# A change to a kernel

A Trainium2 kernel in Tile for eight cores. Each change is traced through the code before it is run; then its result is given, and at the end why.

## The inputs

From the reference program:

~~~python
kernel_name = 'mk_adaln_d1_jaxref_r4_c55e5d'
_drawn_inputs = setup_float32
def setup_float32(seed: int=0):
    np.random.seed(seed)
    _w = jnp.asarray
    def _L0_attn_setup():
        import jax, jax.numpy as jnp
        import numpy as np
        B, T = (4, 512)
        D_MODEL = 256
        N_HEADS = 8
        HEAD_DIM = 64
        KV_LRANK = 64
        def _orthogonalize_per_head(w):
            chunks = w.reshape(N_HEADS, HEAD_DIM, D_MODEL)
            def ns(m):
                A = m @ m.T
                Bm = 1.5 * jnp.eye(HEAD_DIM, dtype=m.dtype) - 0.5 * A
                return Bm @ m
            return jax.vmap(ns)(chunks).reshape(w.shape)
        key = jax.random.key(0)
        ks = jax.random.split(key, 6)
        def lin(k, out_dim, in_dim):
            bound = 1.0 / np.sqrt(in_dim)
            return jax.random.uniform(k, (out_dim, in_dim), jnp.float32, -bound, bound)
        Wq = _orthogonalize_per_head(lin(ks[0], N_HEADS * HEAD_DIM, D_MODEL))
        return {'x': jax.random.normal(ks[1], (B, T, D_MODEL), jnp.float32), 'Wq': Wq, 'Wkv_down': lin(ks[2], KV_LRANK, D_MODEL), 'Wk_up': lin(ks[3], N_HEADS * HEAD_DIM, KV_LRANK), 'Wv_up': lin(ks[4], N_HEADS * HEAD_DIM, KV_LRANK), 'Wo': lin(ks[5], D_MODEL, N_HEADS * HEAD_DIM)}
    _L0_attn_in = _L0_attn_setup()
    def _L0_ffn_setup():
        import jax, jax.numpy as jnp
        import numpy as np
        R = 64
        key = jax.random.key(0)
        k1, k2, k3 = jax.random.split(key, 3)
        B, S, D_IN, D_OUT = (8, 1024, 256, 256)
        x = jax.random.normal(k1, (B, S, D_IN), dtype=jnp.float32)
        weight = jax.random.normal(k2, (D_OUT, D_IN), dtype=jnp.float32) * (1.0 / np.sqrt(D_IN))
        disha = jax.random.normal(k3, (R, D_OUT), dtype=jnp.float32) * 0.01
        return {'x': x, 'weight': weight, 'disha': disha}
    _L0_ffn_in = _L0_ffn_setup()
    _L0_c = _w((lambda *s: np.random.randn(*s).astype(np.float32) * 0.05)(16, 256))
    _L0_wmod = _w((lambda *s: np.random.randn(*s).astype(np.float32) * 0.05)(256, 6 * 256) * 256 ** (-0.5))
    _d = {'L0_attn_x': _L0_attn_in['x'], 'L0_attn_Wq': _L0_attn_in['Wq'], 'L0_attn_Wkv_down': _L0_attn_in['Wkv_down'], 'L0_attn_Wk_up': _L0_attn_in['Wk_up'], 'L0_attn_Wv_up': _L0_attn_in['Wv_up'], 'L0_attn_Wo': _L0_attn_in['Wo'], 'L0_ffn_weight': _L0_ffn_in['weight'], 'L0_ffn_disha': _L0_ffn_in['disha'], 'L0_c': _L0_c, 'L0_wmod': _L0_wmod}
    _x0 = _d['L0_attn_x']
    _d['L0_attn_x'] = jax.random.normal(jax.random.fold_in(jax.random.key(0), 1), (16, 1024, 256), dtype=_x0.dtype)
    del _x0
    return _d
def setup_float32(seed=0):
    import zlib
    import numpy as np
    out = dict(_drawn_inputs(seed))
    spreads = {}
    factors = {'L0_attn_Wq': 8.0,
     'L0_attn_Wkv_down': 8.0,
     'L0_attn_Wk_up': 8.0,
     'L0_attn_Wv_up': 8.0,
     'L0_attn_Wo': 8.0,
     'L0_ffn_weight': 5.997,
     'L0_ffn_disha': 37.496}
    for name, (base, spread) in spreads.items():
        noise = np.random.default_rng([zlib.crc32(name.encode()), seed]).standard_normal(out[name].shape)
        drawn = base * np.exp(spread * noise) if base else spread * noise
        out[name] = jnp.asarray(drawn.astype(out[name].dtype))
    for name, factor in factors.items():
        out[name] = (out[name] * factor).astype(out[name].dtype)
    return out
def setup_inputs():
    return {k: jnp.asarray(v).astype(jnp.bfloat16) for k, v in setup_float32(0).items()}
~~~

## The kernel

This version passes the check below.

~~~python
import concourse.tile as tile
from concourse import bass, mybir
from concourse.libnrt import (
    PhysicalAddress,
    get_dma_mask_from_physical,
    logical_to_physical_core_id,
)
from concourse.masks import make_identity
F32 = mybir.dt.float32
F16 = mybir.dt.float16
BF = mybir.dt.bfloat16
ACT = mybir.ActivationFunctionType
ALU = mybir.AluOpType
AX = mybir.AxisListType
ENG = mybir.EngineType
N_B = 2
EPS = 1e-5
def input_shard_spec():
    eight = ("core_a", "core_b", "hbm")
    return {
        "L0_attn_x": (eight, None, None),
        "L0_c": (eight, None),
    }
def kernel(tc, ins, outs):
    nc = tc.nc
    x = ins["L0_attn_x"]
    out = outs[0]
    with (
        tc.sbuf_pool(name="const", bufs=1) as const,
        tc.sbuf_pool(name="work", bufs=2) as work,
        tc.psum_pool(name="mx", bufs=2) as mxp,
        tc.psum_pool(name="sp", bufs=1) as sp,
        tc.psum_pool(name="acc", bufs=2) as accp,
    ):
        _body(tc, nc, ins, x, out, const, work, mxp, sp, accp)
def _body(tc, nc, ins, x, out, const, work, mxp, sp, accp):
    V, S, G, T = nc.vector, nc.scalar, nc.gpsimd, nc.tensor
    def ring():
        return mxp.tile([128, 2, 512], F32, tag="mx", name="mx")
    def acc(shape, dt=F32):
        return accp.tile(shape, dt, tag="acc", name="acc")
    xs = [const.tile([128, 4, 256], BF, name=f"x_{f}") for f in range(4)]
    def load_x(f):
        b, qh = divmod(f, 2)
        nc.sync.dma_start(
            xs[f][:],
            x[b, qh * 512 : (qh + 1) * 512, :].rearrange("(p t) d -> p t d", t=4),
        )
    cT = const.tile([128, 2, N_B], BF, name="cT")
    with nc.allow_non_contiguous_dma(reason="512 values of c, transposed"):
        for b in range(N_B):
            nc.scalar.dma_start(
                cT[:, :, b], ins["L0_c"][b, :].rearrange("(k p) -> p k", p=128)
            )
    S.preload_act_table_set("natural_log_exp_and_others")
    load_x(0)
    load_x(1)
    wd = const.tile([64, 256], BF, name="wd")
    nc.sync.dma_start(wd[:], ins["L0_attn_Wkv_down"][:, :])
    wmod = const.tile([128, 2, 1536], BF, name="wmod")
    wmod_v = ins["L0_wmod"].rearrange("(k p) n -> p k n", p=128)
    nc.sync.dma_start(wmod[:, :, 0:512], wmod_v[:, :, 0:512])
    wq = const.tile([128, 4, 256], BF, name="wq")
    nc.sync.dma_start(wq[:], ins["L0_attn_Wq"].rearrange("(k p) n -> p k n", p=128))
    wk = const.tile([128, 4, 64], BF, name="wk")
    nc.sync.dma_start(wk[:], ins["L0_attn_Wk_up"].rearrange("(k p) n -> p k n", p=128))
    load_x(2)
    load_x(3)
    nc.sync.dma_start(wmod[:, :, 512:1536], wmod_v[:, :, 512:1536])
    wo = const.tile([128, 2, 512], BF, name="wo")
    nc.sync.dma_start(wo[:], ins["L0_attn_Wo"].rearrange("(k p) n -> p k n", p=128))
    wv = const.tile([128, 4, 64], BF, name="wv")
    nc.sync.dma_start(wv[:], ins["L0_attn_Wv_up"].rearrange("(k p) n -> p k n", p=128))
    wf = const.tile([128, 2, 256], BF, name="wf")
    nc.sync.dma_start(wf[:], ins["L0_ffn_weight"].rearrange("(k p) n -> p k n", p=128))
    dish = const.tile([128, 256], BF, name="dish")
    for i in range(2):
        nc.sync.dma_start(dish[i * 64 : (i + 1) * 64, :], ins["L0_ffn_disha"][:, :])
    idf = const.tile([128, 128], F32, name="idf")
    make_identity(nc, idf[:])
    id16 = const.tile([128, 128], F16, name="id16")
    G.tensor_copy(id16[:], idf[:])
    idb = const.tile([128, 128], BF, name="idb")
    G.tensor_copy(idb[:], idf[:])
    ones = const.tile([128, 128], F16, name="ones")
    G.memset(ones[:], 0.0)
    G.memset(ones[0:1, :], 16.0)
    G.memset(ones[64:65, :], 16.0)
    N_M = 3
    mrow = []
    m16 = []
    for i in range(N_M):
        t = const.tile([128, 512], F16, name=f"mrow{i}")
        G.memset(t[:], 0.0)
        mrow.append(t)
        t = const.tile([128, 32], F16, name=f"m16_{i}")
        G.memset(t[:], 0.0)
        m16.append(t)
    def stats(src, mv, k):
        st = work.tile([128, 6], F32, tag="bnst", name="bnst", bufs=4)
        V.bn_stats(st[:], src)
        V.bn_aggr(mv[:, k, :], st[:])
    def rstd_of(mv, rs, ks):
        ln = work.tile([128, 8], F32, tag="lnv", name="lnv")
        S.activation(ln[:, ks], mv[:, ks, 1], ACT.Ln, bias=eps_t[:, 0:1])
        S.activation(rs[:, ks], ln[:, ks], ACT.Exp, scale=-0.5)
    eps_t = const.tile([128, 1], F32, name="eps_t")
    V.memset(eps_t[:], EPS)
    xn = [None, None]
    lnst = {}
    def ln1_stats(b, half):
        if half == 0:
            mv = work.tile([128, 8, 2], F32, tag="mv1", name="mv1")
            rs = work.tile([128, 8], F32, tag="rs1", name="rs1")
            nb = work.tile([128, 8], F32, tag="nb1", name="nb1")
            lnst[b] = mv, rs, nb
            xn[b] = work.tile([128, 8, 256], F16, tag="xn", name="xn", bufs=1)
        mv, rs, nb = lnst[b]
        for k in range(half * 4, half * 4 + 4):
            stats(xs[b * 2 + half][:, k % 4, :], mv, k)
        ks = slice(half * 4, half * 4 + 4)
        rstd_of(mv, rs, ks)
        V.scalar_tensor_tensor(
            nb[:, ks], mv[:, ks, 0], -1.0, rs[:, ks], ALU.mult, ALU.mult
        )
    def ln1_norm(b, half, on_act):
        mv, rs, nb = lnst[b]
        for i in range(4):
            k = half * 4 + i
            src = xs[b * 2 + half][:, i, :]
            if i in on_act:
                S.activation(
                    xn[b][:, k, :], src, ACT.Identity,
                    scale=rs[:, k : k + 1], bias=nb[:, k : k + 1],
                )
            else:
                V.tensor_scalar(
                    xn[b][:, k, :], src, mv[:, k, 0:1], rs[:, k : k + 1],
                    ALU.subtract, ALU.mult,
                )
    sil = const.tile([128, 2, N_B], F32, name="sil")
    sil_b = const.tile([128, 3, 2, N_B], BF, name="sil_b")
    modT = const.tile([128, 4, 2, N_B], F32, name="modT")
    gate = const.tile([128, 2, N_B, 256], F32, name="gate")
    def silu_c():
        cf = work.tile([128, 2, N_B], F32, tag="cf", name="cf", bufs=1)
        V.tensor_copy(cf[:], cT[:])
        e = work.tile([128, 2, N_B], F32, tag="ce", name="ce", bufs=1)
        V.tensor_scalar_max(e[:], cf[:], -80.0)
        S.activation(e[:], e[:], ACT.Exp, scale=-1.0)
        V.tensor_scalar_add(e[:], e[:], 1.0)
        V.reciprocal(e[:], e[:])
        V.tensor_mul(sil[:], cf[:], e[:])
        rem = work.tile([128, 2, N_B], F32, tag="crem", name="crem", bufs=1)
        V.tensor_copy(sil_b[:, 0], sil[:])
        V.tensor_sub(rem[:], sil[:], sil_b[:, 0])
        V.tensor_copy(sil_b[:, 1], rem[:])
        V.tensor_sub(rem[:], rem[:], sil_b[:, 1])
        V.tensor_copy(sil_b[:, 2], rem[:])
        G.tensor_copy(rep[:], sil_b[:].unsqueeze(4).to_broadcast([128, 3, 2, N_B, 128]))
    rep = work.tile([128, 3, 2, N_B, 128], BF, tag="x1b", name="silrep", bufs=1)
    def modulation_T(js):
        ps = acc([128, 2, 2, N_B])
        for i, j in enumerate(js):
            blk = (0, 1, 3, 4)[j]
            for c in range(2):
                n = 0
                for k in range(2):
                    for s in range(2):
                        T.matmul(
                            ps[:, i, c, :],
                            lhsT=wmod[:, k, blk * 256 + c * 128 : blk * 256 + (c + 1) * 128],
                            rhs=sil_b[:, s, k, :],
                            start=n == 0, stop=n == 3,
                        )
                        n += 1
        for i, j in enumerate(js):
            V.tensor_scalar_add(modT[:, j], ps[:, i], float(j % 2))
    def gates(b):
        ps = acc([128, 2, 256])
        for j, blk in enumerate((2, 5)):
            n = 0
            for k in range(2):
                for s in range(3):
                    T.matmul(
                        ps[:, j, :], lhsT=rep[:, s, k, b, :],
                        rhs=wmod[:, k, blk * 256 : (blk + 1) * 256],
                        start=n == 0, stop=n == 5,
                    )
                    n += 1
        g = work.tile([128, 2, 256], F32, tag="x1T", name="graw", bufs=1)
        S.copy(g[:], ps[:])
        pos = work.tile([128, 2, 256], F32, tag="oT", name="gpos")
        neg = work.tile([128, 2, 256], F32, tag="oT", name="gneg")
        G.tensor_scalar_max(pos[:], g[:], 0.25)
        G.tensor_scalar_min(neg[:], g[:], -0.25)
        G.tensor_scalar(g[:], g[:], 0.0, None, ALU.is_ge)
        G.tensor_sub(pos[:], pos[:], neg[:])
        G.tensor_mul(pos[:], pos[:], g[:])
        G.tensor_add(gate[:, :, b, :], pos[:], neg[:])
    wdT = const.tile([128, 2, 128], F16, name="wdT")
    A = const.tile([128, 2, 4, 2, 64], F16, name="A")
    Bg = [const.tile([128, 4, 256], F16, name=f"Bg{b}") for b in range(N_B)]
    sbrow = [const.tile([128, 256], F32, name=f"sbrow{b}") for b in range(N_B)]
    avg = const.tile([128, 128], F32, name="avg")
    G.memset(avg[:], 1.0 / 256.0)
    W2g = [const.tile([128, 2, 256], F16, name=f"W2g{b}") for b in range(N_B)]
    def weights_q():
        ps = acc([128, 2, 64], BF)
        for k in range(2):
            T.transpose(ps[:, k, :], wd[:, k * 128 : (k + 1) * 128], idb[0:64, 0:64])
        for i in range(2):
            S.copy(wdT[:, :, i * 64 : (i + 1) * 64], ps[:])
        pa = ring()
        for h in range(2):
            for c in range(2):
                for p in range(4):
                    T.matmul(
                        pa[:, h, c * 256 + p * 64 : c * 256 + (p + 1) * 64],
                        lhsT=wq[h * 64 : (h + 1) * 64, p, c * 128 : (c + 1) * 128],
                        rhs=wk[h * 64 : (h + 1) * 64, p, :],
                        start=True, stop=True,
                    )
        for h in range(2):
            S.mul(
                A[:, :, :, h, :],
                pa[:, h, :].rearrange("d (c p r) -> d c p r", c=2, p=4),
                0.125,
            )
    woT = const.tile([128, 4, 256], BF, name="woT")
    W2 = const.tile([128, 2, 256], F32, name="W2")
    Bw = {}
    def w_oT(half):
        ps = acc([128, 2, 256], BF)
        for j in range(2):
            for o in range(2):
                T.transpose(
                    ps[:, j, o * 128 : (o + 1) * 128],
                    wo[:, o, (half * 2 + j) * 128 : (half * 2 + j + 1) * 128],
                    idb[:],
                )
        S.copy(woT[:, half * 2 : half * 2 + 2, :], ps[:])
    def w_2():
        ps = acc([128, 2, 256], BF)
        for c in range(2):
            for o in range(2):
                T.transpose(
                    ps[:, c, o * 128 : (o + 1) * 128],
                    wf[:, o, c * 128 : (c + 1) * 128], idb[:],
                )
        S.copy(W2[:], ps[:])
        G.tensor_tensor(
            W2[:], W2[:], dish[:].unsqueeze(1).to_broadcast([128, 2, 256]), ALU.add
        )
    def w_B(half):
        if half == 0:
            Bw[0] = const.tile([128, 4, 256], F16, name="Bw")
        pb = acc([128, 2, 256])
        for j in range(2):
            p = half * 2 + j
            for h in range(2):
                hs = slice(h * 64, (h + 1) * 64)
                T.matmul(
                    pb[hs, j, :],
                    lhsT=wv[hs, p, :], rhs=woT[hs, p, :], start=True, stop=True,
                )
        S.copy(Bw[0][:, half * 2 : half * 2 + 2, :], pb[:])
    def w_Bg(b):
        for half in range(2):
            hs = slice(half * 2, half * 2 + 2)
            G.tensor_tensor(
                Bg[b][:, hs], Bw[0][:, hs],
                gate[:, 0, b, :].unsqueeze(1).to_broadcast([128, 2, 256]), ALU.mult,
            )
    wg_ = {}
    def w_f0(b):
        wg = work.tile([128, 2, 256], F32, tag="x1h", name="wg", bufs=1)
        wg_[b] = wg
        G.tensor_tensor(
            wg[:], W2[:],
            gate[:, 1, b, :].unsqueeze(1).to_broadcast([128, 2, 256]), ALU.mult,
        )
        w16 = work.tile([128, 2, 256], F16, tag="w16", name="w16", bufs=1)
        G.tensor_copy(w16[:], wg[:])
        rep2 = work.tile([128, 2, 128], F16, tag="sbrep", name="sbrep", bufs=1)
        G.tensor_copy(rep2[:], modT[:, 2, :, b].unsqueeze(2).to_broadcast([128, 2, 128]))
        for c in range(2):
            G.tensor_scalar(
                wg[:, c, :], wg[:, c, :], modT[:, 3, c, b : b + 1], None, ALU.mult
            )
        wg_[b] = wg, w16, rep2
    def w_f1(b):
        wg, w16, rep2 = wg_[b]
        ps = acc([128, 2, 256])
        for c in range(2):
            T.matmul(
                ps[:, 0, :], lhsT=rep2[:, c, :], rhs=w16[:, c, :],
                start=c == 0, stop=c == 1,
            )
        for c in range(2):
            T.matmul(
                ps[:, 1, :], lhsT=avg[:], rhs=wg[:, c, :], start=c == 0, stop=c == 1
            )
        S.copy(sbrow[b][:], ps[:, 0, :])
        cm = work.tile([128, 256], F32, tag="cm", name="cm", bufs=1)
        S.copy(cm[:], ps[:, 1, :])
        G.tensor_tensor(
            W2g[b][:], wg[:], cm[:].unsqueeze(1).to_broadcast([128, 2, 256]), ALU.subtract
        )
    hT, latd, lat16, latn = {}, {}, {}, {}
    def prep_hT(b, half):
        if half == 0:
            hT[b] = work.tile([128, 2, 1024], F16, tag="hT", name="hT")
        ps = acc([128, 2, 512], F16)
        for c in range(2):
            for k in range(4):
                T.transpose(
                    ps[:, c, k * 128 : (k + 1) * 128],
                    xn[b][:, half * 4 + k, c * 128 : (c + 1) * 128], id16[:],
                )
        for c in range(2):
            o = hT[b][:, c, half * 512 : (half + 1) * 512]
            if c == 0:
                V.tensor_scalar(
                    o, ps[:, c], modT[:, 1, c, b : b + 1], modT[:, 0, c, b : b + 1],
                    ALU.mult, ALU.add,
                )
            else:
                S.activation(
                    o, ps[:, c], ACT.Identity,
                    scale=modT[:, 1, c, b : b + 1], bias=modT[:, 0, c, b : b + 1],
                )
    lf = {}
    def prep_lat(b, th):
        if th == 0:
            lat16[b] = work.tile([128, 1024], F16, tag="lat16", name="lat16")
            lf[b] = work.tile([128, 1024], F32, tag="x1", name="lf")
        sl = slice(th * 512, (th + 1) * 512)
        ps = acc([128, 512])
        for c in range(2):
            T.matmul(
                ps[:], lhsT=wdT[:, c, :], rhs=hT[b][:, c, sl], start=c == 0, stop=c == 1
            )
        if b == 0:
            V.tensor_scalar_mul(lat16[b][:, sl], ps[:], 1.0 / 16.0)
        else:
            S.mul(lat16[b][:, sl], ps[:], 1.0 / 16.0)
        S.copy(lf[b][:, sl], ps[:])
    def prep_diff(b):
        d = work.tile([128, 1024], F16, tag="latd", name="latd")
        latd[b] = d
        eff = work.tile([128, 128], F32, tag="eff", name="eff", bufs=1)
        for c in range(8):
            sl = slice(c * 128, (c + 1) * 128)
            if c == 0:
                G.tensor_copy(d[:, sl], lf[b][:, sl])
                G.tensor_copy(eff[:], d[:, sl])
                continue
            G.tensor_sub(d[:, sl], lf[b][:, sl], eff[:])
            if c < 7:
                G.tensor_add(eff[:], eff[:], d[:, sl])
    def prep_latn(b):
        ln = work.tile([128, 8, 65], F16, tag="latn", name="latn")
        latn[b] = ln
        ps = acc([128, 8, 64])
        for k in range(8):
            for c in range(2):
                T.matmul(
                    ps[:, k, :], lhsT=hT[b][:, c, k * 128 : (k + 1) * 128],
                    rhs=wdT[:, c, 0:64], start=c == 0, stop=c == 1,
                )
        G.memset(ln[:, :, 64:65], 1.0)
        S.copy(ln[:, :, 0:64], ps[:])
    units = [(b, qh, p) for b in range(N_B) for qh in range(2) for p in range(4)]
    NU = len(units)
    qT, mp, P, O = {}, {}, {}, {}
    On = {}
    mt = {}
    HS = (slice(0, 64), slice(64, 128))
    def q_proj(u):
        b, qh, p = units[u]
        ps = acc([128, 512])
        for c in range(2):
            T.matmul(
                ps[:], lhsT=A[:, c, p, :, :].rearrange("d h r -> d (h r)"),
                rhs=hT[b][:, c, qh * 512 : (qh + 1) * 512],
                start=c == 0, stop=c == 1,
            )
        q = work.tile([128, 512], F16, tag="qT", name="qT", bufs=8)
        S.copy(q[:], ps[:])
        qT[u] = q
    def max_mm(u, i, h):
        b, qh, p = units[u]
        t, kh = i // 2, i % 2
        if (u, i) not in mt:
            mt[(u, i)] = mxp.tile([128, 2, 512], F32, tag="mx", name="mx")
        T.matmul(
            mt[(u, i)][:, h, :], lhsT=qT[u][HS[h], t * 128 : (t + 1) * 128],
            rhs=lat16[b][HS[h], kh * 512 : (kh + 1) * 512], start=True, stop=True,
        )
    def max_red(u, i):
        t, kh = i // 2, i % 2
        if i == 0:
            mp[u] = work.tile([128, 2, 2, 4], F32, tag="mp", name="mp", bufs=3)
        V.tensor_reduce(mp[u][:, kh, :, t], mt.pop((u, i))[:], AX.X, ALU.max, negate=True)
    def max_out(u):
        m = m16[u % N_M]
        V.tensor_tensor(
            m[:].rearrange("p (t e) -> p e t", e=8)[:, 0:2],
            mp[u][:, 0], mp[u][:, 1], ALU.min,
        )
        mT = work.tile([128, 32], F16, tag="mT", name="mT", bufs=3)
        V.transpose(mT[:], m[:])
        for h in range(2):
            nc.sync.dma_start(
                mrow[u % N_M][h * 64 : h * 64 + 1, :].rearrange(
                    "o (n i) -> o n i", n=16
                ),
                mT[:].rearrange("(n e) i -> e n i", e=8)[h],
            )
    def m_add(u, h):
        T.matmul(
            sbank[h][:], lhsT=ones[HS[h], :], rhs=mrow[u % N_M][HS[h], :],
            start=True, stop=False, skip_group_check=True,
        )
    sbank = [sp.tile([128, 512], F32, name=f"sbank{h}") for h in range(2)]
    def st_mm(u, c, h):
        b, qh, p = units[u]
        hs = HS[h]
        if c == 0:
            if h == 0:
                P[u] = work.tile([128, 8, 2, 512], F16, tag="P", name="P", bufs=2)
        T.matmul(
            sbank[h][:].rearrange("k (b t i) -> k b t i", b=4, t=4),
            lhsT=latd[b][hs, c * 128 : (c + 1) * 128],
            rhs=qT[u][hs, :].rearrange("r (t b i) -> r b t i", t=4, b=4),
            start=False, stop=True, skip_group_check=True,
        )
    def st_exp(u, c, h):
        S.activation(
            P[u][:, c, h, :].rearrange("k (t b i) -> k b t i", t=4, b=4),
            sbank[h][:].rearrange("k (b t i) -> k b t i", b=4, t=4), ACT.Exp,
        )
    def p_tile(u, ks, c, h, t):
        return P[u][ks, c, h, t * 128 : (t + 1) * 128]
    def av_mm(u, half, ts):
        b, qh, p = units[u]
        if half == 0 and 0 in ts:
            O[u] = [acc([128, 4, 65]) for h in range(2)]
        for t in ts:
            for c in range(8):
                for h in (half, 1 - half):
                    ks = HS[h ^ half]
                    T.matmul(
                        O[u][h][:, t, :], lhsT=p_tile(u, ks, c, h, t),
                        rhs=latn[b][ks, c, :],
                        start=half == 0 and c == 0 and t == 0,
                        stop=half == 1 and c == 7, skip_group_check=True,
                    )
    def av_stream(u, cs):
        b, qh, p = units[u]
        if 0 in cs:
            O[u] = [acc([128, 4, 65]) for h in range(2)]
        for c in cs:
            for h in range(2):
                for t in range(4):
                    T.matmul(
                        O[u][h][:, t, :], lhsT=p_tile(u, slice(0, 128), c, h, t),
                        rhs=latn[b][:, c, :],
                        start=c == 0 and t == 0, stop=c == 7, skip_group_check=True,
                    )
    of_ = {}
    def o_copy(u, h):
        if h == 0:
            of_[u] = work.tile([128, 2, 4, 65], F32, tag="of", name="of")
        S.copy(of_[u][:, h], O[u][h][:])
    def o_norm(u):
        b, qh, p = units[u]
        if p == 0:
            On[(b, qh)] = work.tile([128, 4, 8, 64], F16, tag="On", name="On")
        rc = work.tile([128, 2, 4], F32, tag="rc", name="rc")
        V.reciprocal(rc[:], of_[u][:, :, :, 64])
        for h in range(2):
            G.tensor_tensor(
                On[(b, qh)][:, :, p * 2 + h, :], of_[u][:, h, :, 0:64],
                rc[:, h].unsqueeze(2).to_broadcast([128, 4, 64]), ALU.mult,
            )
    def o_last(u):
        b, qh, p = units[u]
        rc = work.tile([128, 2, 4], F32, tag="rc", name="rc")
        for h in range(2):
            V.reciprocal(rc[:, h], O[u][h][:, :, 64])
            V.tensor_tensor(
                On[(b, qh)][:, :, p * 2 + h, :], O[u][h][:, :, 0:64],
                rc[:, h].unsqueeze(2).to_broadcast([128, 4, 64]), ALU.mult,
            )
    outsb = {}
    gbuf = [const.tile([128, 7, 4, 256], BF, name=f"gbuf{f}") for f in range(4)]
    oT, x1, x1h, x1b, x1T, mv2, rs2 = {}, {}, {}, {}, {}, {}, {}
    def ph_tr(f, tt, on_dve=False):
        b, qh = divmod(f, 2)
        ps = acc([128, 2, 4, 128], F16)
        for j in range(2):
            for p in range(4):
                T.transpose(
                    ps[:, j, p, :],
                    On[(b, qh)][:, tt * 2 + j, p * 2 : p * 2 + 2, :].rearrange(
                        "q h r -> q (h r)"
                    ),
                    id16[:],
                )
        oT[(f, tt)] = work.tile([128, 2, 4, 128], F16, tag="oT", name="oT")
        if on_dve:
            V.tensor_copy(oT[(f, tt)][:], ps[:])
        else:
            S.copy(oT[(f, tt)][:], ps[:])
    def ph_op(f, tt):
        b, qh = divmod(f, 2)
        if tt == 0:
            x1h[f] = work.tile([128, 4, 256], F16, tag="x1h", name="x1h", bufs=1)
            x1b[f] = work.tile([128, 4, 256], F32, tag="x1b", name="x1b", bufs=1)
            mv2[f] = work.tile([128, 8, 2], F32, tag="mv2", name="mv2")
            rs2[f] = work.tile([128, 8], F32, tag="rs2", name="rs2")
        po = acc([128, 2, 256])
        for j in range(2):
            for p in range(4):
                T.matmul(
                    po[:, j, :], lhsT=oT[(f, tt)][:, j, p, :], rhs=Bg[b][:, p, :],
                    start=p == 0, stop=p == 3,
                )
        ts = slice(tt * 2, tt * 2 + 2)
        V.tensor_tensor(x1h[f][:, ts, :], po[:], xs[f][:, ts, :], ALU.add)
        for t in (tt * 2, tt * 2 + 1):
            stats(x1h[f][:, t, :], mv2[f], t)
        G.tensor_tensor(
            x1b[f][:, ts, :], x1h[f][:, ts, :],
            sbrow[b][:].unsqueeze(1).to_broadcast([128, 2, 256]), ALU.add,
        )
    def ph_rs(f, tts):
        for tt in tts:
            rstd_of(mv2[f], rs2[f], slice(tt * 2, tt * 2 + 2))
    def ph_xt(f, tts=(0, 1)):
        n = len(tts)
        ps = acc([128, 2, n * 256], F16)
        for c in range(2):
            for i in range(2 * n):
                T.transpose(
                    ps[:, c, i * 128 : (i + 1) * 128],
                    x1h[f][:, tts[0] * 2 + i, c * 128 : (c + 1) * 128], id16[:],
                )
        if f not in x1T:
            x1T[f] = work.tile([128, 2, 512], F16, tag="x1T", name="x1T", bufs=1)
        S.copy(x1T[f][:, :, tts[0] * 256 : tts[0] * 256 + n * 256], ps[:])
    def ph_ff(f, tt):
        b, qh = divmod(f, 2)
        if tt == 0:
            outsb[f] = work.tile([128, 4, 256], BF, tag="ob", name="ob", bufs=3)
        pf = acc([128, 2, 256])
        for j in range(2):
            t = tt * 2 + j
            for c in range(2):
                T.matmul(
                    pf[:, j, :], lhsT=x1T[f][:, c, t * 128 : (t + 1) * 128],
                    rhs=W2g[b][:, c, :], start=c == 0, stop=c == 1,
                )
        for j in range(2):
            t = tt * 2 + j
            V.scalar_tensor_tensor(
                outsb[f][:, t, :], pf[:, j, :], rs2[f][:, t : t + 1], x1b[f][:, t, :],
                ALU.mult, ALU.add,
            )
    pieces = [(0, 0, 4), (1, 0, 4), (2, 0, 4), (3, 0, 2), (3, 2, 2)]
    def exchange(cc, send_i, store_is):
        def logical(arm, r):
            return logical_to_physical_core_id(
                arm.logical - arm.logical % 8 + r,
                arm.node_id_4 if hasattr(arm, "node_id_4") else 0,
                trn_type="TRN2",
            )
        for arm in tc.SwitchCoreId([ENG.Pool, ENG.SP], n=128):
            me = arm.logical % 8
            if me and send_i is not None:
                f, t0, nt = pieces[send_i]
                dst = logical(arm, 0)
                pa = PhysicalAddress.from_phys(dst, node_id=arm.pa.node_id)
                cc.remote_dma(
                    gbuf[f][:, me - 1, t0 : t0 + nt], outsb[f][:, t0 : t0 + nt],
                    remote_sem=cc.sems[send_i], pid=pa.pnc, routing_id=pa.rid,
                    dma_engine_mask=get_dma_mask_from_physical(arm.pa.phys, dst),
                )
            if not me:
                if send_i == 0:
                    cc.wait_entry_barrier(synchronizes=[gbuf[0][:]])
                for i in store_is:
                    f, t0, nt = pieces[i]
                    ts = slice(t0, t0 + nt)
                    view = out.rearrange("(r b) (q p t) d -> b q p r t d", b=N_B, q=2, t=4)[
                        f // 2, f % 2
                    ]
                    total = 0
                    for k in range(1, 8):
                        mask = get_dma_mask_from_physical(logical(arm, k), arm.pa.phys)
                        total += bin(mask).count("1")
                    nc.sync.dma_start(view[:, 0, ts], outsb[f][:, ts])
                    cc.wait_inc(cc.sems[i], total, acquire=[gbuf[f][:, :, ts]])
                    if nt == 4:
                        nc.sync.dma_start(
                            view[:, 1:8].rearrange("p r t d -> p r (t d)"),
                            gbuf[f][:].rearrange("p r t d -> p r (t d)"),
                        )
                    else:
                        nc.sync.dma_start(
                            view[:, 1:8, ts].rearrange("p r t d -> p r (t d)"),
                            gbuf[f][:, :, ts].rearrange("p r t d -> p r (t d)"),
                        )
    LAG = 12
    misc = {}
    def at(g, f, *args):
        misc.setdefault(g, []).append((f, args))
    def slot(u, c):
        return LAG + 8 * u + c
    with tc.collective(
        replica_groups=[list(range(8))], shared_outs=[g[:] for g in gbuf],
        sems=len(pieces),
    ) as cc:
        silu_c()
        ln1_stats(0, 0)
        ln1_norm(0, 0, (0, 1, 2, 3))
        ln1_stats(0, 1)
        modulation_T((0, 1))
        prep_hT(0, 0)
        ln1_norm(0, 1, (3,))
        weights_q()
        prep_hT(0, 1)
        for th in range(2):
            prep_lat(0, th)
        q_proj(0)
        prep_diff(0)
        ln1_stats(1, 0)
        ln1_stats(1, 1)
        at(0, q_proj, 1)
        at(1, ln1_norm, 1, 0, (0, 1, 2, 3))
        at(1, prep_latn, 0)
        at(2, ln1_norm, 1, 1, (0, 1, 2, 3))
        at(2, q_proj, 2)
        at(3, prep_hT, 1, 0)
        at(4, prep_hT, 1, 1)
        at(5, prep_lat, 1, 0)
        at(6, prep_lat, 1, 1)
        at(6, prep_diff, 1)
        at(7, prep_latn, 1)
        for u in range(3, 8):
            at(5 + u, q_proj, u)
        at(slot(0, 3), gates, 0)
        at(slot(0, 4), w_oT, 0)
        at(slot(0, 5), w_oT, 1)
        at(slot(0, 6), w_2)
        at(slot(0, 7), gates, 1)
        at(slot(1, 4), modulation_T, (2, 3))
        at(slot(1, 5), w_B, 0)
        at(slot(1, 6), w_B, 1)
        at(slot(1, 6), w_Bg, 0)
        at(slot(1, 7), w_f0, 0)
        at(slot(2, 6), w_f1, 0)
        at(slot(2, 7), w_Bg, 1)
        at(slot(3, 2), w_f0, 1)
        at(slot(3, 6), w_f1, 1)
        for u in range(8, NU):
            at(slot(u - 4, 5), q_proj, u)
        for f in range(3):
            v = 4 * f + 4
            at(slot(v, 7), ph_tr, f, 0)
            at(slot(v + 1, 5), ph_tr, f, 1)
            at(slot(v + 1, 6), ph_op, f, 0)
            at(slot(v + 1, 7), ph_op, f, 1)
            at(slot(v + 2, 2), ph_rs, f, (0, 1))
            at(slot(v + 2, 5), ph_xt, f)
            at(slot(v + 2, 6), ph_ff, f, 0)
            at(slot(v + 2, 7), ph_ff, f, 1)
            at(slot(v + 2, 7), exchange, cc, f, ())
            at(slot(v + 3, 7), exchange, cc, None, (f,))
        with tc.manual_schedule(engines={ENG.PE, ENG.Activation}):
            for g in range(LAG + NU * 8):
                m = divmod(g, 8) if g < NU * 8 else None
                st = divmod(g - LAG, 8) if g >= LAG else None
                u, c = st or (0, 0)
                if u and c in (1, 2):
                    av_mm(u - 1, 0, (c * 2 - 2, c * 2 - 1))
                if st and c == 0:
                    m_add(u, 0)
                    if m:
                        max_mm(*m, 1)
                    st_mm(u, c, 0)
                    m_add(u, 1)
                    st_exp(u, c, 0)
                    if m:
                        max_mm(*m, 0)
                    st_mm(u, c, 1)
                else:
                    if st:
                        st_mm(u, c, 0)
                    if m:
                        max_mm(*m, 1)
                    if st:
                        st_exp(u, c, 0)
                        st_mm(u, c, 1)
                    if m:
                        max_mm(*m, 0)
                if m:
                    max_red(*m)
                    if m[1] == 0 and m[0]:
                        max_out(m[0] - 1)
                    if g == NU * 8 - 1:
                        max_out(NU - 1)
                if st:
                    st_exp(u, c, 1)
                if u and c in (3, 4):
                    av_mm(u - 1, 1, (c * 2 - 6, c * 2 - 5))
                    if c == 4:
                        o_copy(u - 1, 0)
                if u and c == 5:
                    o_copy(u - 1, 1)
                    o_norm(u - 1)
                if u == NU - 1 and c >= 5:
                    av_stream(u, ((0, 1, 2), (3, 4, 5), (6,))[c - 5])
                for f, args in misc.get(g, ()):
                    f(*args)
            av_stream(NU - 1, (7,))
            o_last(NU - 1)
            ph_tr(3, 0)
            ph_tr(3, 1, True)
            ph_op(3, 0)
            ph_op(3, 1)
            ph_xt(3, (0,))
            ph_rs(3, (0,))
            ph_ff(3, 0)
            exchange(cc, 3, ())
            ph_xt(3, (1,))
            ph_rs(3, (1,))
            ph_ff(3, 1)
        exchange(cc, 4, (3, 4))
~~~

## The check

Each version is built for the chip and then run in the instruction-level simulator with its race detector on. The run must end, and the outputs must be finite and agree with the reference within bounds. A version can fail by a data race, a semaphore race, a deadlock, NaN or inf, wrong values, a read of memory that it has not written, or a refusal by the build. The simulator fills memory that was never written with NaN and refuses most reads of bytes that still belong to an earlier tile. Tile gives a tile its slot at its first write; tiles of one tag take their slots in the order in which the code first writes them, while other ready work may be reordered; a deadlock over slots is found when the kernel is built.

## Change 1, to the kernel above

~~~diff
--- before.py
+++ after.py
@@ -512,30 +512,33 @@
         oT[(f, tt)] = work.tile([128, 2, 4, 128], F16, tag="oT", name="oT")
         if on_dve:
             V.tensor_copy(oT[(f, tt)][:], ps[:])
-        else:
-            S.copy(oT[(f, tt)][:], ps[:])
-    def ph_op(f, tt):
+            return
+        S.copy(oT[(f, tt)][:, 0], ps[:, 0])
+        after.append(lambda: S.copy(oT[(f, tt)][:, 1], ps[:, 1]))
+    after = []
+    def ph_op(f, t):
         b, qh = divmod(f, 2)
-        if tt == 0:
+        if t == 0:
             x1h[f] = work.tile([128, 4, 256], F16, tag="x1h", name="x1h", bufs=1)
             x1b[f] = work.tile([128, 4, 256], F32, tag="x1b", name="x1b", bufs=1)
             mv2[f] = work.tile([128, 8, 2], F32, tag="mv2", name="mv2")
             rs2[f] = work.tile([128, 8], F32, tag="rs2", name="rs2")
-        po = acc([128, 2, 256])
-        for j in range(2):
-            for p in range(4):
-                T.matmul(
-                    po[:, j, :], lhsT=oT[(f, tt)][:, j, p, :], rhs=Bg[b][:, p, :],
-                    start=p == 0, stop=p == 3,
-                )
-        ts = slice(tt * 2, tt * 2 + 2)
-        V.tensor_tensor(x1h[f][:, ts, :], po[:], xs[f][:, ts, :], ALU.add)
-        for t in (tt * 2, tt * 2 + 1):
-            stats(x1h[f][:, t, :], mv2[f], t)
-        G.tensor_tensor(
-            x1b[f][:, ts, :], x1h[f][:, ts, :],
-            sbrow[b][:].unsqueeze(1).to_broadcast([128, 2, 256]), ALU.add,
-        )
+        po = acc([128, 256])
+        for p in range(4):
+            T.matmul(
+                po[:], lhsT=oT[(f, t // 2)][:, t % 2, p, :], rhs=Bg[b][:, p, :],
+                start=p == 0, stop=p == 3,
+            )
+        V.tensor_tensor(x1h[f][:, t, :], po[:], xs[f][:, t, :], ALU.add)
+        G.tensor_tensor(x1b[f][:, t, :], x1h[f][:, t, :], sbrow[b][:], ALU.add)
+    def ph_st(f, ts):
+        for t in ts:
+            st = work.tile([128, 6], F32, tag="bnst", name="bnst", bufs=4)
+            V.bn_stats(st[:], x1h[f][:, t, :])
+            st_[(f, t)] = st
+        for t in ts:
+            V.bn_aggr(mv2[f][:, t, :], st_[(f, t)][:])
+    st_ = {}
     def ph_rs(f, tts):
         for tt in tts:
             rstd_of(mv2[f], rs2[f], slice(tt * 2, tt * 2 + 2))
@@ -550,7 +553,12 @@
                 )
         if f not in x1T:
             x1T[f] = work.tile([128, 2, 512], F16, tag="x1T", name="x1T", bufs=1)
-        S.copy(x1T[f][:, :, tts[0] * 256 : tts[0] * 256 + n * 256], ps[:])
+        cs = slice(tts[0] * 256, tts[0] * 256 + n * 256)
+        if n == 1:
+            S.copy(x1T[f][:, :, cs], ps[:])
+            return
+        S.copy(x1T[f][:, 0, cs], ps[:, 0])
+        after.append(lambda: S.copy(x1T[f][:, 1, cs], ps[:, 1]))
     def ph_ff(f, tt):
         b, qh = divmod(f, 2)
         if tt == 0:
@@ -570,7 +578,7 @@
                 ALU.mult, ALU.add,
             )
     pieces = [(0, 0, 4), (1, 0, 4), (2, 0, 4), (3, 0, 2), (3, 2, 2)]
-    def exchange(cc, send_i, store_is):
+    def exchange(cc, send_i, store_is, part=None):
         def logical(arm, r):
             return logical_to_physical_core_id(
                 arm.logical - arm.logical % 8 + r,
@@ -601,18 +609,17 @@
                     for k in range(1, 8):
                         mask = get_dma_mask_from_physical(logical(arm, k), arm.pa.phys)
                         total += bin(mask).count("1")
-                    nc.sync.dma_start(view[:, 0, ts], outsb[f][:, ts])
-                    cc.wait_inc(cc.sems[i], total, acquire=[gbuf[f][:, :, ts]])
-                    if nt == 4:
-                        nc.sync.dma_start(
-                            view[:, 1:8].rearrange("p r t d -> p r (t d)"),
-                            gbuf[f][:].rearrange("p r t d -> p r (t d)"),
-                        )
-                    else:
-                        nc.sync.dma_start(
-                            view[:, 1:8, ts].rearrange("p r t d -> p r (t d)"),
-                            gbuf[f][:, :, ts].rearrange("p r t d -> p r (t d)"),
-                        )
+                    if part == 0:
+                        nc.sync.dma_start(view[:, 0, ts], outsb[f][:, ts])
+                    if part != 1:
+                        cc.wait_inc(cc.sems[i], total, acquire=[gbuf[f][:, :, ts]])
+                    lo, hi = (0, 7) if part is None else ((0, 3), (3, 7))[part]
+                    if part is None:
+                        nc.sync.dma_start(view[:, 0, ts], outsb[f][:, ts])
+                    nc.sync.dma_start(
+                        view[:, 1 + lo : 1 + hi, ts].rearrange("p r t d -> p r (t d)"),
+                        gbuf[f][:, lo:hi, ts].rearrange("p r t d -> p r (t d)"),
+                    )
     LAG = 12
     misc = {}
     def at(g, f, *args):
@@ -666,20 +673,26 @@
         at(slot(3, 2), w_f0, 1)
         at(slot(3, 6), w_f1, 1)
         for u in range(8, NU):
-            at(slot(u - 4, 5), q_proj, u)
+            at(slot(u - 4, 0 if u < 9 else 7 if u % 4 == 1 else 0), q_proj, u)
         for f in range(3):
             v = 4 * f + 4
             at(slot(v, 7), ph_tr, f, 0)
             at(slot(v + 1, 5), ph_tr, f, 1)
             at(slot(v + 1, 6), ph_op, f, 0)
             at(slot(v + 1, 7), ph_op, f, 1)
-            at(slot(v + 2, 2), ph_rs, f, (0, 1))
-            at(slot(v + 2, 5), ph_xt, f)
-            at(slot(v + 2, 6), ph_ff, f, 0)
-            at(slot(v + 2, 7), ph_ff, f, 1)
-            at(slot(v + 2, 7), exchange, cc, f, ())
-            at(slot(v + 3, 7), exchange, cc, None, (f,))
-        with tc.manual_schedule(engines={ENG.PE, ENG.Activation}):
+            at(slot(v + 2, 0), ph_st, f, (0, 1))
+            at(slot(v + 2, 5), ph_op, f, 2)
+            at(slot(v + 2, 6), ph_op, f, 3)
+            at(slot(v + 2, 7), ph_xt, f)
+            at(slot(v + 3, 0), ph_st, f, (2, 3))
+            at(slot(v + 3, 2), ph_rs, f, (0, 1))
+            at(slot(v + 3, 5), ph_ff, f, 0)
+            at(slot(v + 3, 6), ph_ff, f, 1)
+            at(slot(v + 3, 6), exchange, cc, f, ())
+            if f < 2:
+                at(slot(v + 5, 0), exchange, cc, None, (f,), 0)
+                at(slot(v + 6, 0), exchange, cc, None, (f,), 1)
+        with tc.manual_schedule(engines={ENG.PE, ENG.Activation, ENG.DVE}):
             for g in range(LAG + NU * 8):
                 m = divmod(g, 8) if g < NU * 8 else None
                 st = divmod(g - LAG, 8) if g >= LAG else None
@@ -720,21 +733,32 @@
                         o_copy(u - 1, 0)
                 if u and c == 5:
                     o_copy(u - 1, 1)
+                if u and c == 6:
                     o_norm(u - 1)
-                if u == NU - 1 and c >= 5:
-                    av_stream(u, ((0, 1, 2), (3, 4, 5), (6,))[c - 5])
+                if u == NU - 1 and c == 7:
+                    av_stream(u, range(6))
+                todo = after[:]
+                del after[:]
                 for f, args in misc.get(g, ()):
                     f(*args)
-            av_stream(NU - 1, (7,))
+                for f in todo:
+                    f()
+            av_stream(NU - 1, (6, 7))
             o_last(NU - 1)
             ph_tr(3, 0)
             ph_tr(3, 1, True)
+            for f in after:
+                f()
             ph_op(3, 0)
             ph_op(3, 1)
+            ph_st(3, (0, 1))
+            ph_op(3, 2)
+            ph_op(3, 3)
+            ph_st(3, (2, 3))
             ph_xt(3, (0,))
             ph_rs(3, (0,))
             ph_ff(3, 0)
-            exchange(cc, 3, ())
+            exchange(cc, 3, (2,))
             ph_xt(3, (1,))
             ph_rs(3, (1,))
             ph_ff(3, 1)
~~~

### Trace

1. The diff, hunk by hunk.
 - `ph_tr`: the ACT copy of `ps` (tag `acc`, 2 slots) into `oT` (2 slots) is split. Half 1 goes as a lambda into `after`.
 - `ph_op` now takes one `t`, with `po` as [128,256]. Statistics move to `ph_st`, which uses `bnst` (4 slots), `st_` and `mv2`.
 - `ph_xt`: for n=2, half 1 of the `x1T` copy is deferred as well.
 - `exchange`: new `part`. The `gbuf` store is cut into ranks 0..2 and 3..6, and part 1 has no `wait_inc`.
 - Schedule: `q_proj`, most `ph_*` calls and `exchange` change slots, and ENG.DVE joins `manual_schedule`.
 - Loop: `o_norm` moves to c=6, `av_stream` becomes `range(6)` then (6, 7), and `todo` runs after `misc`.
 - Tail: `after` is flushed, four `ph_op` calls run, and piece 2 is stored by `exchange(cc, 3, (2,))`.

2. Closures. Could a lambda bind the wrong tile? `f`, `tt`, `ps` and `cs` are locals of one call to `ph_tr` or `ph_xt`, not the loop's `f`, so each lambda keeps its own. `after` and `st_` are bound in `_body` before any call. `todo = after[:]; del after[:]` comes before `misc`, so a lambda appended at step g runs at g+1, after that step's `misc`.

3. Is `oT` half 1 read before it is written? For f=0, v=4.
 - `ph_tr(0,0)` is at (4,7), and its half 1 at (5,0). `ph_op(0,0)` at (5,6) reads `[:, 0]`; `ph_op(0,1)` at (5,7) reads `[:, 1]`.
 - `ph_tr(0,1)` is at (5,5), half 1 at (5,6). `ph_op(0,2)` and `ph_op(0,3)` at (6,5) and (6,6) read it.
 - f=2 gives (12,7), (13,0), (13,5), (13,6), (14,5), (14,6), in the same order.
 - Tail: `for f in after: f()` stands before `ph_op(3,0)`.
 Every half has its writer earlier in program order.

4. Can a deferred copy hold an `acc` slot until PE and ACT wait on each other? PE, ACT and DVE follow code order, so a deadlock needs a third `acc` tile written before the copy is emitted.
 - (4,7) to (5,0): `q_proj` for u=9 would fall at slot(5,0), but `7 if u % 4 == 1` sends it to (5,7). Likewise u=13 goes to (9,7). No new `acc` tile at (5,0), (9,0) or (13,0).
 - (5,5): both slots held `O[4]`. `o_copy` h=0 is at c=4 and h=1 at c=5, before `misc`. `ps` takes one, `po` at (5,6) the other, then `todo` frees `ps`.
 - (5,7): `q_proj(9)` and `ph_op(0,1)` take two slots, freed by `S.copy` and the DVE add.
 - (6,7) `ph_xt`, then (7,0): `q_proj(11)` takes the second slot, then `todo` copies. The next `acc` tiles are the two of `av_mm` at (7,1).
 - f=2: `ph_xt` at (14,7) and its lambda at (15,0), with no `q_proj` there.
 - Tail: two `ph_tr` tiles use both slots. The flush comes before `po`, so the first slot has its release.
 At most two tiles are open at once.

5. `O[15]`: `av_stream(15, range(6))` runs at (15,7), and `0 in range(6)` allocates both. `ph_ff(2,0)` and `ph_ff(2,1)` at (15,5) and (15,6) have emitted their DVE reads. Chunks 0..5, then 6, 7 cover eight. The single `start` at c=0, t=0 clears the bank's bits, so the other t columns overwrite on first touch, as the Trainium skill's PSUM page says of matmuls without `first_mm`. The exps for c=0..7 were all emitted before.

6. The moved `q_proj`. Max matmuls of unit u start at g=8u.
 - u=8: emitted g=44, needed 64. u=9: 59 against 72. u=13: slot(9,7)=91 against 104. u=15: slot(11,0)=100 against 120.
 - `qT` has 8 slots. u=8 reuses unit 0's, last read at g=19; u=12 at g=76 reuses unit 4's, last read at 51.
 Emission order still ascends in u, so the tag order agrees.

7. `o_norm` at c=6 and `On`: the fourth unit of f=0 is normalised at (4,6), and `ph_tr(0,0)` reads at (4,7). Unit 14 is done at (15,6), and `o_last` does unit 15. `On` has two slots: f=2's first write at (9,6) follows the last f=0 read at (5,5). `of` holds one unit until c=6, and the next is written at c=4 of the following unit, into its second slot.

8. Statistics: `ph_st(0,(0,1))` at (6,0) reads `x1h` t=0,1 from (5,6) and (5,7). `ph_st(0,(2,3))` at (7,0) reads t=2,3 from (6,5) and (6,6). `ph_rs` at (7,2) reads all four `mv2` rows; `ph_ff` at (7,5) uses `rs2`. Two `bnst` tiles are open per call, of four. In the tail all four rows precede the two `ph_rs` calls.

9. Single-slot tags. `x1h[0]` is last read by `ph_xt` at (6,7) and `ph_st` at (7,0); `x1h[1]` is first written at (9,6). `x1b[0]` is last read at (7,6) and `x1T[0]` too; `x1T[1]` starts at (10,7). For f=3 all come in the tail, after f=2's `ph_ff` at (15,6). `ph_op`'s operands are all [128,256]; `po` in PSUM is read by DVE only, while GpSimd reads `x1h` and `sbrow`, both SBUF.

10. DVE in code order: does one of its instructions wait on something emitted later? `max_red` reads tiles whose two `max_mm` come earlier in the same g. `max_out` follows. `reciprocal` in `o_norm` reads `of` from c=4 and c=5. `ph_op`'s add follows its matmuls. No backward edge appears.

11. `exchange`, part 1 without a wait. Does it read `gbuf` before the peers' data?
 - f=0: send at (7,6); part 0 at (9,0) waits `cc.wait_inc(cc.sems[i], total, acquire=[gbuf[f][:, :, ts]])` over all seven ranks, then stores ranks 0..2. Part 1 at (10,0) stores 3..6.
 - The acquire names the whole range, so part 1's read of the same tile is recorded after it; both stores are issued on SP.
 - f=1: (11,6), (13,0), (14,0). f=2: send (15,6), stored by `exchange(cc, 3, (2,))` with `part=None`. Pieces 3 and 4 come last.
 - Each sem is waited once. Own rows are stored once, in part 0 or None. 0..3 and 3..7 cover all seven.
 How `acquire` is carried between two `SwitchCoreId` blocks is not printed.

12. A hang on core 0? Its SP can stall in `wait_inc`, delaying its `mrow` DMAs, but peers send without waiting for core 0's progress beyond the entry barrier, whose place (`send_i == 0`) still precedes the first store. `outsb` has three slots: `outsb[3]` reuses that of f=0, whose read is at (9,0).

13. Views: `view[:, 1 + lo : 1 + hi, ts]` is [128, hi-lo, nt, 256], with t and d adjacent on both sides, so `(t d)` merges for nt=4 and nt=2. DMA shapes match.

14. No fault is found. The riskiest accesses are the deferred `acc` copies, closed by `0 if u < 9 else 7 if u % 4 == 1 else 0`, and part 1's `gbuf` read, closed by part 0's `acquire` over all ranks. The version is expected to pass; the residual doubt is a slot cycle through GpSimd, or the tracking of that acquire.

Verdict before the run: it passes the check (chance of passing: 82 in 100).

### Result

The version passed the check.

## Why change 1 passed

A near version deadlocked:

~~~text
concourse.bass_interp.DeadlockException: Deadlock detected!
Tile acc_4635 (needed by I-4636, InstMatmult from kernel.py::570) is waiting for a slot of tag 'acc' (without tag= or offset=, a tile's tag is its name) of pool 'acc' (bufs=2); all of that tag's slots are held by acc_4608, acc_4609.
If the tiles on a line above must be live at the same time, raise bufs= for their tag or give some of them another tag.
Core 0, ins I-4637, InstMatmult from kernel.py::570 deadlocked waiting for instruction I-4636, InstMatmult from kernel.py::570 to start in instruction I-4637
[cut]
~~~

From that version to this one:

~~~diff
--- before.py
+++ after.py
@@ -612,5 +612,6 @@
                     if part == 0:
                         nc.sync.dma_start(view[:, 0, ts], outsb[f][:, ts])
-                    cc.wait_inc(cc.sems[i], total, acquire=[gbuf[f][:, :, ts]])
+                    if part != 1:
+                        cc.wait_inc(cc.sems[i], total, acquire=[gbuf[f][:, :, ts]])
                     lo, hi = (0, 7) if part is None else ((0, 3), (3, 7))[part]
                     if part is None:
@@ -689,6 +690,7 @@
             at(slot(v + 3, 6), ph_ff, f, 1)
             at(slot(v + 3, 6), exchange, cc, f, ())
-            at(slot(v + 4 + (f < 2), 0), exchange, cc, None, (f,), 0)
-            at(slot(v + 5 + (f < 2), 0) if f < 2 else slot(v + 4, 1), exchange, cc, None, (f,), 1)
+            if f < 2:
+                at(slot(v + 5, 0), exchange, cc, None, (f,), 0)
+                at(slot(v + 6, 0), exchange, cc, None, (f,), 1)
         with tc.manual_schedule(engines={ENG.PE, ENG.Activation, ENG.DVE}):
             for g in range(LAG + NU * 8):
@@ -734,6 +736,6 @@
                 if u and c == 6:
                     o_norm(u - 1)
-                if u == NU - 1 and c >= 5:
-                    av_stream(u, ((0, 1, 2), (3, 4, 5), (6,))[c - 5])
+                if u == NU - 1 and c == 7:
+                    av_stream(u, range(6))
                 todo = after[:]
                 del after[:]
@@ -742,5 +744,5 @@
                 for f in todo:
                     f()
-            av_stream(NU - 1, (7,))
+            av_stream(NU - 1, (6, 7))
             o_last(NU - 1)
             ph_tr(3, 0)
@@ -757,5 +759,5 @@
             ph_rs(3, (0,))
             ph_ff(3, 0)
-            exchange(cc, 3, ())
+            exchange(cc, 3, (2,))
             ph_xt(3, (1,))
             ph_rs(3, (1,))
~~~

The tightest place is unit 15's accumulators. `acc` has two slots, and `av_stream` takes both for `O[u]` when `0 in cs`. They are released only by `o_last(NU - 1)`, after the loop. `ph_ff(2, 0)` and `ph_ff(2, 1)` are scheduled at (15,5) and (15,6), and each needs a slot for `pf`. `manual_schedule` keeps PE in code order.

The near version opened `O[15]` under `c >= 5`, and that line stands before the `misc` loop. At (15,5) both slots were therefore gone before `pf` asked for one. Its matmul stood ahead of the later `av_stream` matmuls that had to finish before `o_last` could release anything.

The message fits. `acc_4608` and `acc_4609`, the pair made by `[acc([128, 4, 65]) for h in range(2)]`, hold every slot while `acc_4635` waits. The 25 numbers between them match the 24 matmuls of chunks (0, 1, 2) and the `ob` tile that `ph_ff(2, 0)` makes before `pf`. Counting lines from the hunk headers, `kernel.py::570` is the `T.matmul(` of `pf` in `ph_ff`.

Here `if u == NU - 1 and c == 7` opens `O[15]` one step after `ph_ff(2, 1)`, the last `ph_ff` in the loop. The reads of its `pf` are already emitted, and no `acc` tile is requested at (15,7) after it. Chunks `range(6)` and `(6, 7)` still cover all eight. The rule, that a held slot blocks an in-order queue, comes from the message and the code.

On a chip. No chip run of this version is shown, and a pass in the simulator leaves that open.

The trace in hindsight. The forecast was right. Step 5 decided it: `O[15]` opens at (15,7), after both `ph_ff` calls for f=2.

Step 12 is false in "Its SP can stall in `wait_inc`", and step 11 likewise in saying that part 0 "waits" there: this `wait_inc` executes nothing and holds no engine; later accesses to the acquired `gbuf` range wait.

Step 9 is false in "`ph_op`'s operands are all [128,256]": the `lhsT`, `oT[(f, t // 2)][:, t % 2, p, :]`, is [128,128]. Steps 1 and 11 call the stored pieces ranks 0..2 and 3..6; those are indices into `gbuf`, and `gbuf[f][:, me - 1, t0 : t0 + nt]` makes them ranks 1..3 and 4..7.

Step 14 named the `q_proj` slot expression as closing one of its riskiest accesses; the near run's deadlock came from the `c >= 5` line that `c == 7` replaced.

Its doubt about how `acquire` carries to part 1 rested on unprinted builder behaviour. Later reads of the acquired buffer wait for the count, and the pass agrees.

To carry over. When a change moves work between steps of an in-order schedule, list for each step which tiles hold a tag's slots and where each release is emitted, and check that no tile of that tag is first written between an accumulator's opening and its release once the slots are full.
